# A change to a kernel

A Trainium2 kernel in raw Bass. Each change is traced through the code before it is run; then its result is given, and at the end why.

## The inputs

From the reference program:

~~~python
kernel_name = 'mk_audio_tower_d2_tok_audfeat512_r4_7dc85b'
~~~

The reference program's inputs, by name, type and shape:

~~~text
x: float32 [8, 64, 750]
L0_tok_weight: float32 [128, 64, 9]
L0_tok_bias: float32 [128]
L0_attn_Wq: float32 [128, 64]
L0_attn_bq: float32 [64]
L0_attn_Wk: float32 [128, 64]
L0_attn_bk: float32 [64]
L0_attn_Wv: float32 [128, 128]
L0_attn_bv: float32 [128]
L0_attn_gamma: float32 [128]
L0_attn_beta: float32 [128]
L0_ffn_Wr: float32 [128, 8]
L0_ffn_W1: float32 [8, 128, 512]
L0_ffn_b1: float32 [8, 512]
L0_ffn_W2: float32 [8, 512, 128]
L0_ffn_b2: float32 [8, 128]
L1_attn_Wq: float32 [128, 128]
L1_attn_bq: float32 [128]
L1_attn_Wk: float32 [128, 128]
L1_attn_bk: float32 [128]
L1_attn_Wv: float32 [128, 128]
L1_attn_bv: float32 [128]
L1_attn_Wo: float32 [128, 128]
L1_attn_bo: float32 [128]
L1_ffn_Wr: float32 [128, 8]
L1_ffn_br: float32 [8]
L1_ffn_W1: float32 [8, 128, 512]
L1_ffn_b1: float32 [8, 512]
L1_ffn_W2: float32 [8, 512, 128]
L1_ffn_b2: float32 [8, 128]
~~~

## The kernel

This version passes the check below. Parts that the changes do not touch are left out, as marked.

~~~python
from contextlib import ExitStack
import concourse.bass as bass
import concourse.mybir as mybir
import numpy as np
F32, BF16, FP16 = mybir.dt.float32, mybir.dt.bfloat16, mybir.dt.float16
I32 = mybir.dt.int32
ALU = mybir.AluOpType
ACT = mybir.ActivationFunctionType
AX = mybir.AxisListType
class Tensors:
    pass
BATCH, C_IN, SEQ = 8, 64, 750
D = 128
# ... lines 14 to 16 left out
TILES = SEQ // TILE
PAIRS = TILES // 2
HALF = SEQ // 2
TOKENS = BATCH * SEQ
# ... lines 21 to 24 left out
EXPERTS = 8
CAPACITY = 1024
CHUNKS = 16
REGION = 6144
ROW1 = 2 * D + 1
NO_TOKEN = 8191
MAX_TILES = TOKENS // 128 + EXPERTS
STEPS_OF_GROUP = 12
# ... lines 33 to 37 left out
F_TILES = HIDDEN // 128
# ... lines 39 to 42 left out
def tile_layout(rows):
    return rows.rearrange("(i p) d -> p i d", p=TILE)
def constants(nc, ctx):
    T = Tensors()
    T.resid = ctx.enter_context(nc.sbuf_tensor("resid", [TILE, ALL_TILES, D], F32))
    T.ident = ctx.enter_context(nc.sbuf_tensor("ident", [128, 128], F32))
    T.ident16 = ctx.enter_context(nc.sbuf_tensor("ident16", [128, 128], BF16))
    T.minus_half = ctx.enter_context(nc.sbuf_tensor("minus_half", [128, 8], F32))
    T.expert_start = ctx.enter_context(nc.sbuf_tensor("expert_start", [128, 1], I32))
    T.partition = ctx.enter_context(nc.sbuf_tensor("partition", [128, 1], I32))
    T.chunk_of = ctx.enter_context(nc.sbuf_tensor("chunk_of", [128, 1], I32))
    T.start_of = ctx.enter_context(nc.sbuf_tensor("start_of", [128, EXPERTS], F32))
    T.steps = ctx.enter_context(nc.sbuf_tensor("steps", [128, HALF + 1], FP16))
# ... lines 56 to 74 stand in the diff
    sp.dma_start(T.resid[:, n * TILES:(n + 1) * TILES, :],
                 rows[n * SEQ:(n + 1) * SEQ, :].rearrange("(p i) d -> p i d", i=TILES)).then_inc(semaphore, 16)
def late_weights(nc, ctx, T):
    def sb(name, shape):
        return ctx.enter_context(nc.sbuf_tensor(name, shape, F32))
    T.wq_sb, T.wk_sb, T.wv_sb = sb("d_w_q", [D, D]), sb("d_w_k", [D, D]), sb("d_w_v", [D, D + EXPERTS])
    T.bq_sb, T.bk_sb = sb("d_b_q", [D, 1]), sb("d_b_k", [D, 1])
    T.bv_sb, T.bo_sb = sb("d_b_v", [TILE, D]), sb("d_b_o", [TILE, D])
    T.wo_sb = sb("d_w_o", [D, D + EXPERTS])
    T.wr_sb = sb("d_w_r", [D, EXPERTS])
    T.br_sb = sb("d_b_r", [TILE, EXPERTS])
    T.w1_sb = sb("experts_w1", [D, EXPERTS, ROW_W1])
    T.w2_sb = sb("experts_w2", [128, EXPERTS * F_TILES * D])
# ... lines 88 to 93 stand in the diff
                     (T.bv_sb[:], a1["bv"].partition_broadcast(TILE)), (T.bo_sb[:], a1["bo"].partition_broadcast(TILE)),
                     (T.br_sb[:], f1["br"].partition_broadcast(TILE)), (T.wr_sb[:], f1["Wr"]),
                     (T.b2_sb[:], f1["b2"].rearrange("e d -> (e d)").partition_broadcast(128)),
                     (T.w1_sb[:], f1["W1"].rearrange("e p f -> p e f")),
                     (T.w2_sb[:].rearrange("p (e f d) -> p e f d", e=EXPERTS, f=F_TILES),
                      f1["W2"].rearrange("e (f p) d -> p e f d", p=128))):
        sp.dma_start(dst, src).then_inc(T.weights_loaded, 16)
def prepare(nc, T):
    with ExitStack() as ctx:
        filled = ctx.enter_context(nc.semaphore("filled"))
        made = ctx.enter_context(nc.semaphore("identities_made"))
        block = ctx.enter_context(nc.Block())
        @block.gpsimd
        def _(pool):
            pool.memset(T.zeros[:], 0.0).then_inc(filled, 1)
            pool.memset(T.blank[:], 0.0).then_inc(filled, 1)
            pool.memset(T.minus_half[:], -0.5).then_inc(made, 1)
            pool.wait_ge(filled, 2)
            for m in (T.ident, T.ident16):
# ... lines 113 to 123 stand in the diff
            dve.tensor_scalar(T.center[:], T.ident[:], -1.0 / D, None, ALU.add)
            dve.tensor_scalar(T.expert_start[:], T.partition[:], CHUNK_BITS, CAPACITY_BITS,
                              ALU.logical_shift_right, ALU.logical_shift_left)
# ... lines 127 to 133 stand in the diff
        def sem(name):
            return ctx.enter_context(nc.semaphore(name))
# ... lines 136 to 171 left out
        mv2 = sb("mv2", [TILE, TILES, 2])
        ve2 = sb("ve2", [TILE, TILES])
        rs2 = sb("rs2", [TILE, TILES])
# ... lines 175 to 178 left out
        ps = ctx.enter_context(nc.psum_tensor("ps", [128, 8, 512], F32))
# ... lines 180 to 222 left out
        def _(sp):
# ... lines 224 to 238 left out
            def step(b, has_make, has_attend, has_close):
                if has_make:
# ... lines 241 to 244 left out
                if has_close:
                    c = b - 1
                    row, tile = sp.snap(SEQ * c), sp.snap(TILES * c)
                    sp.wait_ge(x2_ready, PAIRS * (c + 1))
                    sp.dma_start(tile_layout(x2_rows[bass.ds(row, SEQ), :]), x2[:]).then_inc(x2_stored, 16)
                    sp.dma_start(tile_layout(h2_rows[bass.ds(row, SEQ), :]),
                                 T.resid[:, bass.ds(tile, TILES), :]).then_inc(h2_stored, 16)
# ... lines 252 to 257 stand in the diff
            step(BATCH - 2, True, True, True)
            step(BATCH - 1, False, True, True)
# ... lines 260 to 264 left out
        def _(pe):
            def make(b, n):
# ... lines 267 to 270 left out
                if n < 3:
                    if n == 0:
                        pe.wait_ge(x_loaded, 32 * (b + 1))
                    for i in (2 * n, 2 * n + 1):
                        for m in range(TAP_PAIRS):
                            at = TILE * i + 2 * m
                            mm = pe.matmul(bank[0:TILE, D * (i % 2):D * (i % 2) + D], xpad[:, at:at + TILE],
                                           w_conv[:, m, :], start=(m == 0), stop=(m == TAP_PAIRS - 1))
                elif n < 6:
                    g = n - 3
                    pe.wait_ge(xn_ready, PAIRS * b + g + 1)
                    for i in (2 * g, 2 * g + 1):
                        mm = pe.transpose(bank[:, 128 * (i % 2):128 * (i % 2) + TILE], xn[:, i, :], T.ident[0:TILE, 0:TILE])
                else:
                    h = n - 6
                    mm = pe.matmul(bank[:, 0:HALF], w_qk[:], xnT[:, h * HALF:(h + 1) * HALF], start=True, stop=True)
                mm.then_inc(make_done, 1)
            def close(b, n):
                wait(pe, close_read, CLOSES * b + min(n, 3))
                if n < 3:
                    pe.wait_ge(x2_ready, PAIRS * b + n + 1)
                    for i in (2 * n, 2 * n + 1):
                        mm = pe.transpose(ps_close[:, 128 * (i % 2):128 * (i % 2) + TILE], x2[:, i, :], T.ident[0:TILE, 0:TILE])
# ... lines 294 to 593 left out
def select_tokens(nc, T, logits_rows, x2_rows):
    with ExitStack() as ctx:
        def sb(name, shape, dt=F32):
            return ctx.enter_context(nc.sbuf_tensor(name, shape, dt))
        def sem(name):
            return ctx.enter_context(nc.semaphore(name))
# ... lines 600 to 610 left out
        before = sb("chunks_before", [128, EXPERTS, CHUNKS])
# ... lines 612 to 625 left out
        zeros = sb("p_zeros", [128, HALF])
        rank = sb("rank", [128, HALF])
        chosen = sb("chosen", [128, HALF])
        table = sb("p_table", [128, HALF + 1])
# ... lines 630 to 635 left out
        ps = ctx.enter_context(nc.psum_tensor("p_ps", [128, 8, 512], F32))
# ... lines 637 to 643 left out
        counted = sem("counted")
# ... lines 645 to 781 left out
def experts_by_token_choice(nc, T, x2_rows, h2_rows, w1, b1, w2, b2):
    GROUP = 4
    GROUPS = EXPERTS * CAPACITY // (GROUP * 128)
    RING = 4
    LOOK_AHEAD = 3
    PER_EXPERT = GROUPS // EXPERTS
    with ExitStack() as ctx:
        def sb(name, shape, dt=F32):
            return ctx.enter_context(nc.sbuf_tensor(name, shape, dt))
        def sem(name):
            return ctx.enter_context(nc.semaphore(name))
# ... lines 793 to 806 left out
        ps = ctx.enter_context(nc.psum_tensor("c_ps", [128, 8, 512], F32))
# ... lines 808 to 845 left out
            def scatter(G):
                if G and G % PER_EXPERT == 0:
                    for last in range(G - PER_EXPERT, G):
                        pool.wait_ge(scattered[last % RING], 64 * (last // RING + 1))
                pool.wait_ge(y_scaled, G + 1)
                for i in range(GROUP):
                    pool.indirect_dma_start(
                        out=h2_rows[:, :], out_offset=bass.IndirectOffsetOnAxis(ap=ids_out[:, G % RING, i:i + 1], axis=0),
                        in_=ys[:, G % RING, i, :], in_offset=None, compute_op=ALU.add).then_inc(scattered[G % RING], 16)
# ... lines 855 to 923 left out
        def _(dve):
# ... lines 925 to 928 left out
            def find(G):
                r = G % RING
                for i in range(GROUP):
# ... lines 932 to 938 left out
                    dve.scalar_tensor_tensor(ids[:, r, i:i + 1], ps_look[:, i % 2, HALF:HALF + 1], float(HALF),
                                             count[:, i % 2:i % 2 + 1], ALU.mult, ALU.add).then_inc(ids_ready, 1)
            def scale(G):
# ... lines 942 to 944 left out
                dve.tensor_tensor(ysum[:], ps_y[:, G % 2, :].rearrange("p (i d) -> p i d", d=D),
                                  b2_sb[e % 2][:, :].unsqueeze(1).to_broadcast([128, GROUP, D]), ALU.add).then_inc(y_read, 1)
# ... lines 947 to 949 left out
                dve.tensor_tensor(ys[:, r], ysum[:], xs[:, r, :, D + e:D + e + 1].to_broadcast([128, GROUP, D]),
                                  ALU.mult).then_inc(y_scaled, 1)
            for G in range(GROUPS + LOOK_AHEAD):
                if G < GROUPS:
                    if G % PER_EXPERT == 0:
                        reach(G // PER_EXPERT)
# ... lines 956 to 995 stand in the diff
    def sem(name):
        return ctx.enter_context(nc.semaphore(name))
    STEPS = 2 * STEPS_OF_GROUP
    GROUP_HEADS = HEADS // 2
# ... lines 1000 to 1003 left out
    PIECES_AT = {0: (("W0", 2),), 1: (("T0", 0),), 2: (("T1", 0),), 3: (("Q0", 0),), 4: (("Q0", 1),), 5: (("Q1", 0),),
                 6: (("Q1", 1),), 7: (("K0", 0),), 8: (("K0", 1),), 9: (("K1", 0),), 10: (("K1", 1),), 11: (("C0", 0),),
# ... lines 1006 to 1013 stand in the diff
    xnT = sb("d_xnT", [D, SEQ])
# ... lines 1015 to 1023 left out
    rows = sb("d_rows", [TILE, TILES, ROW1])
# ... lines 1025 to 1031 left out
    mv1, mv2 = sb("d_mv1", [TILE, TILES, 2]), sb("d_mv2", [TILE, TILES, 2])
    ve1, ve2 = sb("d_ve1", [TILE, TILES]), sb("d_ve2", [TILE, TILES])
    rs1, rs2 = sb("d_rs1", [TILE, TILES]), sb("d_rs2", [TILE, TILES])
# ... lines 1035 to 1039 left out
    filled = sb("d_filled", [128, H + 1, EXPERTS])
    place_f = sb("d_place_f", [TILE, H])
    place = sb("d_place", [TILE, TILES], I32)
    region_i = sb("d_region_i", [128, EXPERTS], I32)
    backwards_i = sb("d_backwards_i", [TILE, EXPERTS], I32)
# ... lines 1045 to 1050 stand in the diff
    high_ready, middle_ready = sem("d_high_ready"), sem("d_middle_ready")
    zeroed, consts = sem("d_zeroed"), sem("d_consts")
# ... lines 1053 to 1056 left out
    std_ready, rows_ready = sem("d_std_ready"), sem("d_rows_ready")
# ... lines 1058 to 1061 left out
    v_ready = sem("d_v_ready")
    scores_done, weights_ready = sem("d_scores_done"), sem("d_weights_ready")
# ... lines 1064 to 1070 stand in the diff
    def wait(eng, semaphore, value):
        if not isinstance(value, int) or value > 0:
            eng.wait_ge(semaphore, value)
    def shown(b):
        return b + 1 < BATCH, b + 2 < BATCH, b >= 1
    def side_products():
        numbers = {}
        names = [(0, name) for name in FIRST]
        for b in range(BATCH - 1):
            names += [(b + 1, name) for name in MAKES]
            names += [(b - 1, name) for name in ("C0", "W1") if b]
# ... lines 1082 to 1094 left out
    def store_split(eng, b, which):
        for g in range(2):
            wait(eng, stack_loaded[g], 96 * b)
        eng.wait_ge(split_ready[which], b + 1)
        eng.dma_start((split_q, split_k)[which].rearrange("s r t -> r s t"), parts[:, which]).then_inc(split_stored[which], 16)
    def load_stack(eng, b, which, g):
        eng.wait_ge(split_stored[which], 16 * (b + 1))
        wait(eng, scores_done, 2 * (STEPS * (b - 1) + STEPS_OF_GROUP * (g + 1)))
        heads = slice(GROUP_HEADS * g, GROUP_HEADS * (g + 1))
        to, stored, firsts = ((qs, split_q, (0, 0, 0)), (ks, split_k, (0, 1, 2)))[which]
        stored_rows = stored.rearrange("s (r h) t -> (s r) h t", h=HEADS)
        R = HEAD_D
# ... lines 1107 to 1119 stand in the diff
        for which in range(2):
            load_stack(sp, 0, which, 1)
        for n in range(2, BATCH):
            load_residual(sp, T, h3_rows, n, h3_loaded[2])
        for b in range(1, BATCH):
            for which in range(2):
                store_split(sp, b, which)
# ... lines 1127 to 1134 stand in the diff
                end = min(c + 32, columns)
                mm = pe.matmul(out[c:end], lhsT[:, c:end], rhs, tile_position=(0, c), **flags)
            return mm
# ... lines 1138 to 1140 left out
        def turn(b, n):
            bank = begin(b, f"T{n}")
            pe.wait_ge(xn_ready, 2 * b + n + 1)
            for i in range(H):
                mm = pe.transpose(bank[:, 128 * i:128 * i + TILE], xn[:, H * n + i, :], T.ident[0:TILE, 0:TILE])
            mm.then_inc(side_done, 1)
        def project(b, name, lo, hi):
            bank = begin(b, name)
            w, h = {"Q": T.wq_sb, "K": T.wk_sb}[name[0]], int(name[1])
            mm = by_blocks(bank[:, lo:hi], w[:], xnT[:, h * HALF + lo:h * HALF + hi], D, start=True, stop=True)
            if hi == HALF:
                mm.then_inc(side_done, 1)
        def value_tile(b, n, i):
            bank = begin(b, f"V{n}")
            at = TILE * (H * n + i)
            mm = by_blocks(bank[0:TILE, WIDE * i:WIDE * i + WIDE], xnT[:, at:at + TILE], T.wv_sb[:], TILE,
                           start=True, stop=True)
            if i == H - 1:
                mm.then_inc(side_done, 1)
        def output_tile(b, half, i):
            bank = begin(b, f"W{half}")
            pe.wait_ge(ao_ready, 2 * b + half + 1)
            at = HALF * half + TILE * i
            mm = by_blocks(bank[0:TILE, WIDE * i:WIDE * i + WIDE], ao[:, at:at + TILE], T.wo_sb[:], TILE,
                           start=True, stop=True)
            if i == H - 1:
                mm.then_inc(side_done, 1)
        def counts(b, half):
            bank = begin(b, f"C{half}")
            pe.wait_ge(chosen_ready, 2 * b + half + 1)
            which = chosen[:].rearrange("p i e -> p (i e)")
            pe.matmul(bank[0:TILE, 0:H * EXPERTS], earlier[:], which, start=True, stop=True)
            pe.matmul(bank[:, 64:64 + H * EXPERTS], ones[:], which, start=True, stop=True).then_inc(side_done, 1)
        def beside(b, s):
            has_make, _, has_close = shown(b)
            for name, piece in (PIECES_AT[s] if has_make else LAST_PIECES_AT.get(s, ())):
                kind, n = name[0], int(name[1])
                if kind == "T":
                    turn(b + 1, n)
                if kind in "QK":
# ... lines 1181 to 1188 stand in the diff
                    output_tile(b if s > 0 else b - 1, 0, piece)
        def scores(b, s, u):
# ... lines 1191 to 1193 left out
            wait(pe, weights_ready, 2 * (STEPS * b + s) + u - 1)
            for j in range(2):
                head = GROUP_HEADS * g + 2 * u + j
                mm = by_blocks(ps_scores[u][:, j, :], ks[:, head, i * TILE:(i + 1) * TILE],
                               qs[:, head, half * HALF:(half + 1) * HALF], TILE, start=True, stop=True)
            mm.then_inc(scores_done, 1)
        def values(b, s, u):
            g, half, i = s // STEPS_OF_GROUP, s % STEPS_OF_GROUP // TILES, s % TILES
            begins = g == 0 and i == 0
            if u == 0:
# ... lines 1204 to 1207 left out
                pe.wait_ge(weights_ready, 2 * (STEPS * b + s) + 2)
# ... lines 1209 to 1213 left out
            for j in range(GROUP_HEADS):
                mm = pe.matmul(ps_ao[half][32 * j:32 * j + 32, columns], v_wide[:, i, GROUP_HEADS * g + j, :],
                               weights[:, s % WEIGHT_RING, j, columns], start=begins,
                               stop=(g == 1 and i == TILES - 1 and u == 1), tile_position=(0, 32 * j))
            if u == 1 or begins:
                mm.then_inc(av_done, 1)
# ... lines 1220 to 1232 left out
        pe.transpose(ps[:, 1, 0:D], T.wo_sb[:, 0:D], T.ident[:]).then_inc(route_done, 1)
        pe.transpose(ps[:, 2, 0:TILE], T.bo_sb[:], T.ident[0:TILE, 0:TILE]).then_inc(route_done, 1)
# ... lines 1235 to 1240 left out
        for name in FIRST:
            kind, n = name[0], int(name[1])
            if kind == "T":
                turn(0, n)
            if kind in "KQ":
                project(0, name, 0, HALF)
            if kind == "V":
# ... lines 1248 to 1251 left out
            scores(0, 0, u)
        for b in range(BATCH):
# ... lines 1254 to 1262 stand in the diff
            act.wait_ge(side_done, side[0, name] + 1)
            act.activation(parts[:, which, (0, 2)[which], h * HALF:(h + 1) * HALF], side_bank(0, name)[:, 0:HALF], ACT.Identity,
# ... lines 1265 to 1268 left out
        def step(b):
            for s in range(STEPS):
                n = STEPS * b + s
# ... lines 1272 to 1275 left out
        for n, (to, src) in enumerate(((wo_turned[:], ps[:, 1, 0:D]), (bo_turned[:], ps[:, 2, 0:TILE]),
                                       (T.wv_sb[:, D:WIDE], ps[:, 3, 0:EXPERTS]), (T.wo_sb[:, D:WIDE], ps[:, 4, 0:EXPERTS]),
                                       (bo_route[:], ps[0:TILE, 5, 0:EXPERTS]))):
# ... lines 1279 to 1286 left out
        first_middle(0)
        store_split(act, 0, 0)
# ... lines 1289 to 1296 stand in the diff
        pool.iota(region_i[:], pattern=[[REGION, EXPERTS]], base=0, channel_multiplier=0).then_inc(consts, 1)
        pool.iota(backwards_i[:], pattern=[[-1, EXPERTS]], base=EXPERTS, channel_multiplier=0).then_inc(consts, 1)
        pool.iota(token_i[:], pattern=[[1, TILES]], base=0, channel_multiplier=TILES).then_inc(consts, 1)
        pool.wait_ge(zeroed, 2)
        pool.affine_select(out=earlier[:], in_=ones[:, 0:TILE], compare_op=ALU.is_gt, fill=0.0, base=0,
                           pattern=[[1, TILE]], channel_multiplier=-1).then_inc(consts, 1)
        def half_of(ap, half):
            return ap[:, H * half:H * half + H]
        def add_bias(b, half):
            wait(pool, h4_ready, 2 * (b - 1) + half + 1)
            pool.tensor_tensor(half_of(hb, half), T.resid[:, bass.ds(TILES * b + H * half, H), :],
                               T.bo_sb[:, :].unsqueeze(1).to_broadcast([TILE, H, D]), ALU.add).then_inc(hb_ready, 1)
        def close_rsqrt(b, half):
# ... lines 1310 to 1319 stand in the diff
            pool.wait_ge(rs1_done, b + 1)
            pool.tensor_tensor(std[:, b % 2, :], ve1[:], rs1[:], ALU.mult).then_inc(std_ready, 1)
        def prepare_norm(b):
            pool.wait_ge(side_done, side[b - 1, "T1"] + 1)
            for t in range(TILES):
                norm = pool.tensor_scalar(xn[:, t, :], T.resid[:, TILES * b + t, :], mv1[:, t, 0:1], rs1[:, t:t + 1],
                                          ALU.subtract, ALU.mult)
                if t % H == H - 1:
                    norm.then_inc(xn_ready, 1)
        def scatter(b, half, tiles=range(H)):
            pool.wait_ge(place_ready, 2 * b + half + 1)
            pool.wait_ge(rows_ready, 2 * b + half + 1)
            for t in tiles:
                i = H * half + t
                pool.indirect_dma_start(
                    out=moe_rows[:, :], out_offset=bass.IndirectOffsetOnAxis(ap=place[:, i:i + 1], axis=0),
# ... lines 1336 to 1349 stand in the diff
                prepare_norm(b + 2)
            add_bias(b, 1)
            if has_close:
                scatter(b - 1, 1)
        prepare_rsqrt(0)
        pool.wait_ge(T.weights_loaded, 16 * T.LOADS)
        pool.wait_ge(h3_loaded[0], 16)
# ... lines 1357 to 1369 stand in the diff
            return T.resid[:, bass.ds(n, 1), :].rearrange("p a d -> p (a d)")
# ... lines 1371 to 1390 left out
        def take_projected(b, name):
# ... lines 1392 to 1398 left out
            dve.scalar_tensor_tensor(rest[:, which, columns], bank[:, 0:HALF], bias, high, ALU.add, ALU.subtract).then_inc(side_read, 1)
# ... lines 1400 to 1436 left out
        def take_ao(b, half):
            dve.wait_ge(av_done, STEPS * b + STEPS_OF_GROUP + TILES * (half + 1))
            wait(dve, side_done, side[b - 1, f"W{half}"] + 1 if b else 0)
            dve.tensor_copy(ao[:, half * HALF:(half + 1) * HALF], ps_ao[half]).then_inc(ao_ready, 1)
# ... lines 1441 to 1473 left out
        def choose(b, half):
            wide = [TILE, H, EXPERTS]
            dve.wait_ge(rs2_done, 2 * b + half + 1)
            for t in range(H):
                dve.scalar_tensor_tensor(logits[:, t, :], route[:, half, t, :], rs2[:, H * half + t:H * half + t + 1], T.br_sb[:],
                                         ALU.mult, ALU.add)
            dve.drain()
            dve.tensor_reduce(best[:], logits[:], AX.X, ALU.max)
            dve.drain()
            dve.tensor_tensor(first[:], logits[:], best[:, :].unsqueeze(2).to_broadcast(wide), ALU.is_equal)
            dve.drain()
            dve.tensor_tensor(first[:], first[:], backwards[:, :].unsqueeze(1).to_broadcast(wide), ALU.mult)
            dve.drain()
            dve.tensor_reduce(best[:], first[:], AX.X, ALU.max)
            dve.drain()
            dve.tensor_tensor(chosen[:], first[:], best[:, :].unsqueeze(2).to_broadcast(wide), ALU.is_equal)\
                .then_inc(chosen_ready, 1)
        def step(b):
            _, has_prepare, has_close = shown(b)
            for s in range(STEPS):
# ... lines 1494 to 1526 left out
                if has_prepare and s == 13:
                    if b == 0:
                        dve.wait_ge(h3_loaded[2], 16 * (BATCH - 2))
# ... lines 1530 to 1543 stand in the diff
            take_ao(b, 0)
# ... lines 1545 to 1559 stand in the diff
        dve.wait_ge(h3_loaded[0], 16)
        prepare_stats(0)
# ... lines 1562 to 1575 left out
        for g in range(2):
            widen_v(0, g)
# ... lines 1578 to 1590 stand in the diff
def experts_by_router(nc, ctx, T, ps, attention, moe_rows, w1_sb, w2_sb, b2_sb, out_rows):
    RING = 6
    TURNS = MAX_TILES // RING
    assert TURNS * RING == MAX_TILES
    def sb(name, shape, dt=F32):
        return ctx.enter_context(nc.sbuf_tensor(name, shape, dt))
    def sem(name):
        return ctx.enter_context(nc.semaphore(name))
    rows = [sb(f"e_rows_{r}", [128, ROW1]) for r in range(RING)]
# ... lines 1600 to 1602 left out
    base = [sb(f"e_base_{n}", [128, D]) for n in range(2)]
    out = [sb(f"e_out_{r}", [128, D]) for r in range(RING)]
    token = [sb(f"e_token_{r}", [128, 1], I32) for r in range(RING)]
# ... lines 1606 to 1616 left out
    S = Tensors()
    def wait(eng, semaphore, value):
        if not isinstance(value, int) or value > 0:
            eng.wait_ge(semaphore, value)
    def turns(eng, turn):
        turn(0, True, False)
        with eng.Fori(1, TURNS - 1) as it:
# ... lines 1624 to 1637 stand in the diff
        turns(sp, turn)
    def gpsimd(pool):
        out_next = pool.alloc_register("out_next")
        pool.reg_mov(out_next, 1)
        def turn(it, first, last):
            for r in range(RING):
# ... lines 1644 to 1646 left out
                pool.indirect_dma_start(
                    out=out_rows[:, :], out_offset=bass.IndirectOffsetOnAxis(ap=token[r][:], axis=0),
# ... lines 1649 to 1652 left out
    def tensor(pe):
        def turn_x(it, r):
# ... lines 1655 to 1657 left out
            pe.transpose(ps_x[r % 2], rows[r][:, 0:D], T.ident[:]).then_inc(x_done, 1)
        def hidden(it, r):
# ... lines 1660 to 1664 left out
            for f in range(F_TILES):
                mm = pe.matmul(ps_h[r % 2][f], w1_now[r % 2][:, 128 * f:128 * f + 128], xT[r % 2][:], start=True, stop=True)
            mm.then_inc(h_done, 1)
# ... lines 1668 to 1688 left out
    def scalar(act):
# ... lines 1690 to 1712 left out
        act.wait_ge(attention.table_ready, 1)
# ... lines 1714 to 1717 left out
    def vector(dve):
# ... lines 1719 to 1725 left out
            step.then_inc(hT_ready[0], 1)
        def begin(it, r, e):
            j = RING * it + r
            wait(dve, out_ready, j - 1)
            wait(dve, stored[r], 16 * it)
            dve.tensor_copy(token[r][:], rows[r][:, 2 * D:ROW1])
            dve.tensor_tensor(base[r % 2][:], rows[r][:, D:2 * D], b2_sb[:, bass.ds(e * D, D)], ALU.add).then_inc(base_ready, 1)
        def finish(it, r):
            j = RING * it + r
            dve.wait_ge(base_ready, j + 1)
            dve.wait_ge(y_done, j + 1)
            dve.tensor_tensor(out[r][:], ps_y[r % 2], base[r % 2][:], ALU.add).then_inc(out_ready, 1)
# ... lines 1738 to 1746 left out
    S.sync, S.tensor, S.scalar, S.gpsimd, S.vector = sync, tensor, scalar, gpsimd, vector
    return S
def second_layer(nc, T, h3_rows, split_q, split_k, moe_rows, out_rows):
    with ExitStack() as ctx:
        ps = ctx.enter_context(nc.psum_tensor("d_ps", [128, 8, 512], F32))
        attention = sigmoid_attention(nc, ctx, T, ps, h3_rows, split_q, split_k, moe_rows)
        experts = experts_by_router(nc, ctx, T, ps, attention, moe_rows, T.w1_sb, T.w2_sb, T.b2_sb, out_rows)
        block = ctx.enter_context(nc.Block())
        @block.sync
        def _(sp):
# ... lines 1757 to 1759 left out
        def _(pe):
# ... lines 1761 to 1763 left out
        def _(act):
# ... lines 1765 to 1767 left out
        def _(pool):
# ... lines 1769 to 1771 left out
        def _(dve):
            attention.vector(dve)
            experts.vector(dve)
def build(nc, x, conv_w, conv_b, a0, f0, a1, f1, out_rows):
    def scratch(name, shape, dt=F32):
        return nc.dram_tensor(name, shape, dt, kind="Internal").ap()
    x2_rows = scratch("x2_rows", [TOKENS, ROW0])
    residual_rows = scratch("residual_rows", [TOKENS, D])
    logits_rows = scratch("logits_rows", [EXPERTS, TOKENS])
    split_q = scratch("split_q", [PARTS, D, SEQ], BF16)
    split_k = scratch("split_k", [PARTS, D, SEQ], BF16)
    moe_rows = scratch("moe_rows", [EXPERTS * REGION + 128, ROW1])
    with ExitStack() as ctx:
        T = constants(nc, ctx)
# ... lines 1786 to 1792 stand in the diff
def by_head_dimension(w):
    return np.ascontiguousarray(w.reshape(-1, HEADS, HEAD_D).transpose(0, 2, 1).reshape(-1, D))
# ... lines 1795 to 1823 left out
~~~

## The check

Each version is built for the chip and then run in the instruction-level simulator with its race detector on. The run must end, and the outputs must be finite and agree with the reference within bounds. A version can fail by a data race, a semaphore race, a deadlock, NaN or inf, wrong values, a read of memory that it has not written, or a refusal by the build. The simulator fills memory that was never written with NaN and refuses most reads of bytes that still belong to an earlier tile. The race detector takes semaphore waits and drains, with what follows from them, as order. Queue order serves between TensorE's matmuls and transposes, except in the row-tile case below; on another engine it does not order a compute instruction's write after an earlier compute instruction's read, whatever the distance. It also counts as data races, when nothing orders them, two engines on one PSUM bank and 32-partition quadrant, reads included; two matmuls from different row tiles of one tiling mode into one bank and quadrant; and two Pool instructions in which different Q7 cores both read or both write the same 16 partitions, the cores being counted from each operand's start partition. A wait on an engine's compute instruction covers its earlier compute instructions. Most reads of SBUF or PSUM bytes last written under another tensor's name are refused, padding included.

## Change 1, to the kernel above

~~~diff
--- before.py
+++ after.py
@@ -56,19 +56,10 @@
     T.slot_row = ctx.enter_context(nc.sbuf_tensor("slot_row", [128, CAPACITY], F32))
     T.slot_col = ctx.enter_context(nc.sbuf_tensor("slot_col", [128, EXPERTS * SLOT_TILES], F32))
     T.blank = ctx.enter_context(nc.sbuf_tensor("blank", [128, ROW1], F32))
-    T.ends = ctx.enter_context(nc.sbuf_tensor("ends", [1, EXPERTS], I32))
     T.zeros = ctx.enter_context(nc.sbuf_tensor("zeros", [128, 128], F32))
     T.center = ctx.enter_context(nc.sbuf_tensor("center", [128, 128], F32))
-    def row(name, width, dt=F32):
-        return ctx.enter_context(nc.sbuf_tensor(f"table_{name}", [1, width], dt))
-    T.region_i, T.region = row("region_i", EXPERTS, I32), row("region", EXPERTS)
-    T.tile_i, T.tile_f = row("tile_i", MAX_TILES, I32), row("tile_f", MAX_TILES)
-    T.ends_f, T.tiles, T.tiles_to = row("ends_f", EXPERTS), row("tiles", EXPERTS), row("tiles_to", EXPERTS)
-    T.tiles_i = row("tiles_i", EXPERTS, I32)
-    T.passed = ctx.enter_context(nc.sbuf_tensor("table_passed", [1, MAX_TILES, EXPERTS], F32))
-    T.passed_tiles = ctx.enter_context(nc.sbuf_tensor("table_passed_tiles", [1, MAX_TILES, EXPERTS], F32))
-    T.expert_f, T.before_f, T.row_f = row("expert_f", MAX_TILES), row("before_f", MAX_TILES), row("row_f", MAX_TILES)
-    T.expert_of, T.row_of = row("expert_of", MAX_TILES, I32), row("row_of", MAX_TILES, I32)
+    T.tile_table = ctx.enter_context(nc.sbuf_tensor("tile_table", [1, 2, MAX_TILES], I32))
+    T.blanks_stored = ctx.enter_context(nc.semaphore("blanks_stored"))
     T.h3_loaded = [ctx.enter_context(nc.semaphore(f"h3_loaded_{n}")) for n in range(3)]
     return T
 def load_residual(sp, T, rows, n, semaphore):
@@ -88,6 +79,9 @@
     T.b2_sb = sb("e_b2", [128, EXPERTS * D])
     T.weights_loaded = ctx.enter_context(nc.semaphore("late_weights_loaded"))
     T.LOADS = 13
+def store_blanks(sp, T, moe_rows):
+    for e in range(EXPERTS + 1):
+        sp.dma_start(moe_rows[e * REGION:e * REGION + 128, :], T.blank[:]).then_inc(T.blanks_stored, 16)
 def load_late_weights(nc, sp, T, a1, f1):
     for dst, src in ((T.wq_sb[:], a1["Wq"]), (T.wk_sb[:], a1["Wk"]), (T.wv_sb[:, 0:D], a1["Wv"]), (T.wo_sb[:, 0:D], a1["Wo"]),
                      (T.bq_sb[:], a1["bq"]), (T.bk_sb[:], a1["bk"]),
@@ -113,11 +107,9 @@
                 pool.affine_select(out=m[:], in_=T.zeros[:], compare_op=ALU.not_equal, fill=1.0, base=0,
                                    pattern=[[-1, 128]], channel_multiplier=1).then_inc(made, 1)
             pool.memset(T.blank[:, 2 * D:ROW1], float(NO_TOKEN)).then_inc(filled, 1)
-            pool.iota(T.region_i[:], pattern=[[REGION, EXPERTS]], base=0, channel_multiplier=0).then_inc(filled, 1)
-            pool.iota(T.tile_i[:], pattern=[[1, MAX_TILES]], base=0, channel_multiplier=0).then_inc(filled, 1)
             pool.iota(T.partition[:], pattern=[[0, 1]], base=0, channel_multiplier=1).then_inc(made, 1)
             pool.wait_ge(made, 4)
-            pool.wait_ge(filled, 5)
+            pool.wait_ge(filled, 3)
         @block.vector
         def _(dve):
             dve.wait_ge(made, 4)
@@ -127,7 +119,7 @@
             dve.tensor_scalar(T.chunk_of[:], T.partition[:], CHUNKS - 1, None, ALU.bitwise_and)
             dve.drain()
 def conv_and_causal_attention(nc, T, x, conv_w, conv_b, wq, bq, wk, bk, wv, bv, gamma, beta, wr,
-                              h2_rows, x2_rows, logits_rows, a1, f1):
+                              h2_rows, x2_rows, logits_rows, a1, f1, moe_rows):
     with ExitStack() as ctx:
         def sb(name, shape, dt=F32):
             return ctx.enter_context(nc.sbuf_tensor(name, shape, dt))
@@ -252,6 +244,7 @@
             step(-1, True, False, False)
             step(0, True, True, False)
             load_late_weights(nc, sp, T, a1, f1)
+            store_blanks(sp, T, moe_rows)
             step(1, True, True, True)
             with sp.Fori(2, BATCH - 2) as b:
                 step(b, True, True, True)
@@ -956,40 +949,6 @@
                     find(G)
                 if G >= LOOK_AHEAD:
                     scale(G - LOOK_AHEAD)
-def tile_table(dve, T, table_ready):
-    dve.tensor_copy(T.region[:], T.region_i[:])
-    dve.tensor_copy(T.tile_f[:], T.tile_i[:])
-    dve.drain()
-    dve.tensor_copy(T.ends_f[:], T.ends[:])
-    dve.drain()
-    dve.tensor_tensor(T.tiles[:], T.ends_f[:], T.region[:], ALU.subtract)
-    dve.drain()
-    dve.tensor_scalar(T.tiles_i[:], T.tiles[:], 127.0, None, ALU.add)
-    dve.drain()
-    dve.tensor_scalar(T.tiles_i[:], T.tiles_i[:], 7, None, ALU.logical_shift_right)
-    dve.drain()
-    dve.tensor_copy(T.tiles[:], T.tiles_i[:])
-    dve.drain()
-    dve.tensor_tensor_scan(T.tiles_to[:], T.tiles[:], T.zeros[0:1, 0:EXPERTS], 0.0, ALU.add, ALU.add)
-    dve.drain()
-    wide = [1, MAX_TILES, EXPERTS]
-    dve.tensor_tensor(T.passed[:], T.tiles_to[:, :].unsqueeze(1).to_broadcast(wide),
-                      T.tile_f[:, :].unsqueeze(2).to_broadcast(wide), ALU.is_le)
-    dve.drain()
-    dve.tensor_tensor(T.passed_tiles[:], T.passed[:], T.tiles[:, :].unsqueeze(1).to_broadcast(wide), ALU.mult)
-    dve.tensor_reduce(T.expert_f[:], T.passed[:], AX.X, ALU.add)
-    dve.drain()
-    dve.tensor_reduce(T.before_f[:], T.passed_tiles[:], AX.X, ALU.add)
-    dve.tensor_scalar(T.expert_of[:], T.expert_f[:], float(EXPERTS - 1), None, ALU.min)
-    dve.drain()
-    dve.tensor_tensor(T.row_f[:], T.tile_f[:], T.before_f[:], ALU.subtract)
-    dve.drain()
-    dve.tensor_scalar(T.row_f[:], T.row_f[:], 128.0, None, ALU.mult)
-    dve.drain()
-    dve.scalar_tensor_tensor(T.row_f[:], T.expert_f[:], float(REGION), T.row_f[:], ALU.mult, ALU.add)
-    dve.drain()
-    dve.tensor_scalar(T.row_of[:], T.row_f[:], float(EXPERTS * REGION), None, ALU.min).then_inc(table_ready, 1)
-    dve.drain()
 def sigmoid_attention(nc, ctx, T, ps, h3_rows, split_q, split_k, moe_rows):
     def sb(name, shape, dt=F32):
         return ctx.enter_context(nc.sbuf_tensor(name, shape, dt))
@@ -1006,8 +965,8 @@
                  12: (("W1", 0),), 13: (("W1", 1),), 14: (("W1", 2),), 15: (("V0", 0),), 16: (("V0", 1),),
                  17: (("V0", 2),), 18: (("V1", 0),), 19: (("V1", 1),), 20: (("V1", 2),), 21: (("C1", 0),),
                  22: (("W0", 0),), 23: (("W0", 1),)}
-    LAST_PIECES_AT = {0: (("W0", 2),), 2: (("W1", 0),), 3: (("W1", 1),), 4: (("W1", 2),), 6: (("C0", 0),), 11: (("C1", 0),),
-                      19: (("W0", 0), ("W0", 1)), 20: (("W0", 2),), 23: (("C0", 0),)}
+    LAST_PIECES_AT = {0: (("W0", 2),), 2: (("W1", 0),), 3: (("W1", 1),), 4: (("W1", 2),), 8: (("C0", 0),), 13: (("C1", 0),),
+                      19: (("W0", 0), ("W0", 1), ("W0", 2))}
     WIDE = D + EXPERTS
     H = PAIRS
     xn = sb("d_xn", [TILE, TILES, D])
@@ -1045,6 +1004,12 @@
     token_i = sb("d_token_i", [TILE, TILES], I32)
     earlier = sb("d_earlier", [TILE, TILE], BF16)
     ones = sb("d_ones", [TILE, 128], BF16)
+    def table(name, width=EXPERTS, dt=F32):
+        return sb(f"d_table_{name}", [MAX_TILES, width], dt)
+    region_f, tile_f, tile_rows, next_tile = table("region_f"), table("tile_f", 1), table("tile_rows", 1), table("next_tile", 1)
+    counted, tiles_i, tiles, tiles_to = table("counted"), table("tiles_i", dt=I32), table("tiles"), table("tiles_to")
+    spare, back, passed, before = table("spare"), table("back"), table("passed"), table("before")
+    expert_f, before_f, row_f, of_tile = table("expert_f", 1), table("before_f", 1), table("row_f", 1), table("of_tile", 2)
     ps_scores = [ps[0:TILE, 2 * u:2 * u + 2, 0:HALF] for u in range(2)]
     ps_ao = [ps[:, 4 + m, 0:HALF] for m in range(2)]
     h3_loaded = T.h3_loaded
@@ -1064,7 +1029,7 @@
     av_done, ao_ready = sem("d_av_done"), sem("d_ao_ready")
     hb_ready, h4_ready = sem("d_hb_ready"), sem("d_h4_ready")
     chosen_ready = sem("d_chosen_ready")
-    ends_ready, blanks_stored, table_ready = sem("d_ends_ready"), sem("d_blanks_stored"), sem("d_table_ready")
+    of_tile_ready, table_turned, table_ready = sem("d_of_tile_ready"), sem("d_table_turned"), sem("d_table_ready")
     place_ready = sem("d_place_ready")
     placed = [sem(f"d_placed_{half}") for half in range(2)]
     S = Tensors()
@@ -1107,13 +1072,8 @@
         for at, n, first_part in zip((0, 3, 5), (3, 2, 1), firsts):
             eng.dma_start(to[R * at:R * (at + n), heads, :], stored_rows[R * first_part:R * (first_part + n), heads, :])\
                 .then_inc(stack_loaded[g], 16)
-    def store_blanks(eng, experts):
-        for e in experts:
-            at = eng.value_load(T.ends[0:1, e:e + 1], min_val=0, max_val=EXPERTS * REGION)
-            eng.dma_start(moe_rows[bass.ds(at, 128), :], T.blank[:]).then_inc(blanks_stored, 16)
     def sync(sp):
         load_residual(sp, T, h3_rows, 1, h3_loaded[1])
-        sp.dma_start(moe_rows[EXPERTS * REGION:EXPERTS * REGION + 128, :], T.blank[:]).then_inc(blanks_stored, 16)
         store_split(sp, 0, 1)
         load_stack(sp, 0, 1, 0)
         sp.wait_ge(stack_loaded[0], 96)
@@ -1127,8 +1087,6 @@
             for g in range(2):
                 for which in range(2):
                     load_stack(sp, b, which, g)
-        sp.wait_ge(ends_ready, 1)
-        store_blanks(sp, range(0, EXPERTS, 2))
     def tensor(pe):
         def by_blocks(out, lhsT, rhs, columns, **flags):
             for c in range(0, columns, 32):
@@ -1181,8 +1139,8 @@
                     project(b + 1, name, (0, CUT)[piece], (CUT, HALF)[piece])
                 if kind == "V":
                     value_tile(b + 1, n, piece)
-                if kind == "C" and (has_close or s == STEPS - 1):
-                    counts(b if s == STEPS - 1 else b - 1, n)
+                if kind == "C" and has_close:
+                    counts(b - 1, n)
                 if name == "W1" and has_close:
                     output_tile(b - 1, 1, piece)
                 if name == "W0" and (s > 0 or has_close):
@@ -1254,9 +1212,15 @@
             step(b)
         for u in range(2):
             values(BATCH - 1, STEPS - 1, u)
+        counts(BATCH - 1, 0)
         for i in range(H):
             output_tile(BATCH - 1, 1, i)
         counts(BATCH - 1, 1)
+        pe.wait_ge(of_tile_ready, 1)
+        for n in range(2):
+            mm = pe.matmul(ps[0:1, 0, 64 * n:64 * n + MAX_TILES], of_tile[:, n:n + 1], T.ident[0:MAX_TILES, 0:MAX_TILES],
+                           start=True, stop=True)
+        mm.then_inc(table_turned, 1)
     def scalar(act):
         def first_high(which, h):
             name = "QK"[which] + str(h)
@@ -1289,8 +1253,6 @@
         load_stack(act, 0, 0, 0)
         for b in range(BATCH):
             step(b)
-        act.wait_ge(ends_ready, 1)
-        store_blanks(act, range(1, EXPERTS, 2))
     def gpsimd(pool):
         pool.memset(v_wide[:], 0.0).then_inc(zeroed, 1)
         pool.memset(ones[:], 1.0).then_inc(zeroed, 1)
@@ -1310,10 +1272,11 @@
             pool.wait_ge(ve2_done, 2 * b + half + 1)
             pool.tensor_tensor(half_of(rs2, half), half_of(ve2, half), T.minus_half[0:TILE, 0:H], ALU.pow).then_inc(rs2_done, 1)
             pool.wait_ge(rs2_done, 2 * b + half + 1)
-            for t in range(H * half, H * half + H):
-                norm = pool.tensor_scalar(rows[:, t, 0:D], rows[:, t, D:2 * D], mv2[:, t, 0:1], rs2[:, t:t + 1],
-                                          ALU.subtract, ALU.mult)
-            norm.then_inc(rows_ready, 1)
+            if (b, half) != (BATCH - 1, 1):
+                for t in range(H * half, H * half + H):
+                    norm = pool.tensor_scalar(rows[:, t, 0:D], rows[:, t, D:2 * D], mv2[:, t, 0:1], rs2[:, t:t + 1],
+                                              ALU.subtract, ALU.mult)
+                norm.then_inc(rows_ready, 1)
         def prepare_rsqrt(b):
             pool.wait_ge(ve1_done, b + 1)
             pool.tensor_tensor(rs1[:], ve1[:], T.minus_half[0:TILE, 0:TILES], ALU.pow).then_inc(rs1_done, 1)
@@ -1336,14 +1299,17 @@
                     in_=rows[:, i, :], in_offset=None,
                     bounds_check=EXPERTS * REGION - 1, oob_is_err=False).then_inc(placed[half], 16)
         def step(b):
-            _, has_prepare, has_close = shown(b)
+            has_make, has_prepare, has_close = shown(b)
             if has_close:
                 close_rsqrt(b - 1, 0)
+            if not has_make:
+                close_rsqrt(b - 1, 1)
             if b == 2:
                 pool.wait_ge(h3_loaded[2], 16 * (BATCH - 2))
             add_bias(b, 0)
             if has_close:
                 scatter(b - 1, 0)
+            if has_close and has_make:
                 close_rsqrt(b - 1, 1)
             if has_prepare:
                 prepare_rsqrt(b + 2)
@@ -1357,13 +1323,14 @@
         pool.wait_ge(h3_loaded[1], 16)
         prepare_rsqrt(1)
         prepare_norm(1)
+        pool.wait_ge(T.blanks_stored, 16 * (EXPERTS + 1))
         for b in range(BATCH):
             step(b)
         b = BATCH - 1
         close_rsqrt(b, 0)
-        scatter(b, 0, range(H - 1))
+        scatter(b, 0, range(1))
         close_rsqrt(b, 1)
-        scatter(b, 0, range(H - 1, H))
+        scatter(b, 0, range(1, H))
         scatter(b, 1)
     def vector(dve):
         def resid_tile(n):
@@ -1530,14 +1497,49 @@
                     prepare_stats(b + 2)
                 if s == 19:
                     take_ao(b, 0)
+        def last_norm(b):
+            for t in range(H, TILES):
+                norm = dve.tensor_scalar(rows[:, t, 0:D], rows[:, t, D:2 * D], mv2[:, t, 0:1], rs2[:, t:t + 1],
+                                         ALU.subtract, ALU.mult)
+            norm.then_inc(rows_ready, 1)
+        def tile_table():
+            dve.tensor_tensor(counted[:], filled[0:MAX_TILES, 0, :], region_f[:], ALU.subtract)
+            dve.drain()
+            dve.tensor_scalar(tiles_i[:], counted[:], 127.0, None, ALU.add)
+            dve.drain()
+            dve.tensor_scalar(tiles_i[:], tiles_i[:], 7, None, ALU.logical_shift_right)
+            dve.drain()
+            dve.tensor_copy(tiles[:], tiles_i[:])
+            dve.drain()
+            dve.tensor_tensor_scan(tiles_to[:], tiles[:], T.zeros[0:MAX_TILES, 0:EXPERTS], 0.0, ALU.add, ALU.add)
+            dve.scalar_tensor_tensor(spare[:], tiles[:], 128.0, counted[:], ALU.mult, ALU.subtract)
+            dve.drain()
+            dve.tensor_scalar(passed[:], tiles_to[:], tile_f[:, 0:1], None, ALU.is_le, ALU.add, accum_out=expert_f[:])
+            dve.scalar_tensor_tensor(before[:], tiles_to[:], tile_f[:, 0:1], tiles[:], ALU.is_le, ALU.mult)
+            dve.scalar_tensor_tensor(spare[:], tiles[:], 2.0, spare[:], ALU.is_ge, ALU.mult)
+            dve.drain()
+            dve.scalar_tensor_tensor(back[:], tiles_to[:], next_tile[:, 0:1], spare[:], ALU.is_equal, ALU.mult)
+            dve.scalar_tensor_tensor(row_f[:], expert_f[:], float(REGION), tile_rows[:], ALU.mult, ALU.add)
+            dve.tensor_scalar(of_tile[:, 0:1], expert_f[:], float(EXPERTS - 1), None, ALU.min)
+            dve.drain()
+            dve.scalar_tensor_tensor(before[:], before[:], 128.0, back[:], ALU.mult, ALU.add)
+            dve.drain()
+            dve.tensor_reduce(before_f[:], before[:], AX.X, ALU.add)
+            dve.drain()
+            dve.tensor_tensor(row_f[:], row_f[:], before_f[:], ALU.subtract)
+            dve.drain()
+            dve.tensor_scalar(of_tile[:, 1:2], row_f[:], float(EXPERTS * REGION), None, ALU.min).then_inc(of_tile_ready, 1)
+            dve.wait_ge(table_turned, 1)
+            dve.tensor_copy(T.tile_table[:], ps[0:1, 0, 0:128].rearrange("a (n j) -> a n j", n=2)[:, :, 0:MAX_TILES])\
+                .then_inc(table_ready, 1)
         def last_steps(b):
             take_output(b - 1, 0)
             take_ao(b - 1, 1)
             row_stats(b - 1, 0)
             widen_v(b, 1)
+            choose(b - 1, 0)
             take_output(b - 1, 1)
             row_stats(b - 1, 1)
-            choose(b - 1, 0)
             place_rows(b - 1, 0)
             choose(b - 1, 1)
             place_rows(b - 1, 1)
@@ -1545,15 +1547,20 @@
             take_output(b, 0)
             row_stats(b, 0)
             choose(b, 0)
+            take_ao(b, 1)
             place_rows(b, 0)
-            take_ao(b, 1)
             take_output(b, 1)
             row_stats(b, 1)
             choose(b, 1)
+            last_norm(b)
             place_rows(b, 1)
         dve.wait_ge(consts, 4)
         dve.wait_ge(zeroed, 2)
         dve.tensor_copy(filled[:, 0, :], region_i[:])
+        dve.tensor_copy(region_f[:], region_i[0:MAX_TILES, :])
+        dve.tensor_copy(tile_f[:], T.partition[0:MAX_TILES, :])
+        dve.tensor_scalar(next_tile[:], T.partition[0:MAX_TILES, :], 1.0, None, ALU.add)
+        dve.tensor_scalar(tile_rows[:], T.partition[0:MAX_TILES, :], 128.0, None, ALU.mult)
         dve.tensor_copy(backwards[:], backwards_i[:])
         dve.tensor_scalar(rows[:, :, 2 * D], token_i[:], 1.0, float(-SEQ), ALU.mult, ALU.add)
         dve.wait_ge(T.weights_loaded, 16 * T.LOADS)
@@ -1578,13 +1585,10 @@
         for b in range(BATCH - 1):
             step(b)
         last_steps(BATCH - 1)
-        dve.drain()
-        dve.tensor_copy(T.ends[:], filled[0:1, 0, :]).then_inc(ends_ready, 1)
-        tile_table(dve, T, table_ready)
+        tile_table()
     def rows_placed(sp):
         for half in range(2):
             sp.wait_ge(placed[half], 16 * H * BATCH)
-        sp.wait_ge(blanks_stored, 16 * (EXPERTS + 1))
     S.rows_placed, S.table_ready = rows_placed, table_ready
     S.sync, S.tensor, S.scalar, S.gpsimd, S.vector = sync, tensor, scalar, gpsimd, vector
     return S
@@ -1624,14 +1628,14 @@
             turn(it, False, False)
         turn(TURNS - 1, False, True)
     def expert(eng, j):
-        return eng.value_load(T.expert_of[0:1, bass.ds(j, 1)], min_val=0, max_val=EXPERTS - 1)
+        return eng.value_load(T.tile_table[0:1, 0, bass.ds(j, 1)], min_val=0, max_val=EXPERTS - 1)
     def sync(sp):
         sp.wait_ge(attention.table_ready, 1)
         attention.rows_placed(sp)
         def turn(it, first, last):
             for r in range(RING):
                 j = RING * it + r
-                at = sp.value_load(T.row_of[0:1, bass.ds(j, 1)], min_val=0, max_val=EXPERTS * REGION)
+                at = sp.value_load(T.tile_table[0:1, 1, bass.ds(j, 1)], min_val=0, max_val=EXPERTS * REGION)
                 src = moe_rows[bass.ds(at, 128), :]
                 wait(sp, out_ready, j - RING + 1)
                 sp.dma_start(rows[r][:], src).then_inc(rows_loaded[r], 16)
@@ -1786,7 +1790,8 @@
         late_weights(nc, ctx, T)
         prepare(nc, T)
         conv_and_causal_attention(nc, T, x, conv_w, conv_b, a0["Wq"], a0["bq"], a0["Wk"], a0["bk"], a0["Wv"], a0["bv"],
-                                  a0["gamma"], a0["beta"], f0["Wr"], residual_rows, x2_rows[:, 0:D], logits_rows, a1, f1)
+                                  a0["gamma"], a0["beta"], f0["Wr"], residual_rows, x2_rows[:, 0:D], logits_rows, a1, f1,
+                                  moe_rows)
         select_tokens(nc, T, logits_rows, x2_rows)
         experts_by_token_choice(nc, T, x2_rows, residual_rows, f0["W1"], f0["b1"], f0["W2"], f0["b2"])
         second_layer(nc, T, residual_rows, split_q, split_k, moe_rows, out_rows)
~~~

### Trace

1. Hunks in order.
 - `constants`: the `T.ends` and `table_*` rows go. `T.tile_table` [1, 2, MAX_TILES] I32 and semaphore `T.blanks_stored` come in.
 - `store_blanks` becomes a module function with nine stores of `T.blank` into `moe_rows`.
 - `prepare`: two iotas go, and the `filled` wait drops from 5 to 3.
 - The conv function takes `moe_rows`, and SP calls `store_blanks` after the late weights.
 - The old `tile_table` goes. `LAST_PIECES_AT` moves C0, C1 and W0.
 - New `d_table_*` tiles appear on MAX_TILES partitions, with semaphores `of_tile_ready` and `table_turned`.
 - SP and ACT lose the late blank stores.
 - PE: `counts(BATCH - 1, 0)` moves after the loop, and two matmuls into bank 0 follow.
 - Pool: the last norm is skipped, `close_rsqrt(b - 1, 1)` comes earlier in the last step, there is a blanks wait, and the last scatter is split differently.
 - DVE: `last_norm`, a new `tile_table`, a reordered `last_steps`, and start-up constants. The final drain goes.
 - Router: `expert` and `at` are loaded from `T.tile_table`.

2. Sizes: TOKENS = 6000, so MAX_TILES = 46 + 8 = 54, and 9 turns of 6 cover them. The matmul uses `of_tile[:, n:n + 1]` as [54, 1] and an F32 identity [54, 54], giving [1, 54] at columns 0 and 64 of bank 0. This is legal. The second `start=True` clears bits and not data, as the Trainium skill's PSUM page states, and nothing accumulates afterwards.

3. `prepare`: `filled` receives zeros, blank and the NO_TOKEN column, which is 3. `made` receives `minus_half`, two identities and `partition`, which is 4. Both counts match. `T.partition` is written before any later block reads it.

4. Blanks. Stores go to rows e*6144 to e*6144 + 127 for e = 0..8. The last ends at 49280, which is the height of `moe_rows`. Nine stores add 144, and Pool waits `16 * (EXPERTS + 1)` = 144 before any scatter. A scattered row therefore lands after its blank. SP no longer waits for the blanks itself, but it waits for `placed`, and those DMAs were issued after Pool's wait. Order follows.

5. Does a tile read unwritten DRAM now that no blanks sit at an expert's end? Take a count c = 300. `tiles` = (300 + 127) >> 7 = 3, and `spare` = 384 - 300 = 84, kept because 3 >= 2. The last tile has `tiles_to == next_tile`, so `back` = 84. Its row is base + 256 - 84 = base + 172, and it ends at base + 300. For c = 100, `tiles` = 1, `spare` becomes 0, and rows 100..127 are the initial blanks. For c = 0 there is no tile, and the zero `spare` adds nothing where its `tiles_to` equals a neighbour's. Past the end, `expert_f` = 8 and the row is at least 49152. The min caps it at 49152, the blank region, with expert 7. All reads are written.

6. The overlap makes tokens of the last two tiles of an expert run twice. Both write the same values to the same rows of `out_rows`. Does anything order these two indirect DMAs? They use different ring slots. Pool's waits at lines 1644 to 1646 are left out. The DMA page says DMAs on one queue are not ordered. Values are equal either way, since both tiles use the same weights and the same base row. Whether the detector resolves the indices of an indirect scatter is not shown. The previous version's several scatters into `moe_rows[:, :]` run without waits between them, so a whole-tensor reading is excluded, but a per-row reading is not. This remains a risk.

7. Table arithmetic on DVE. Each dependent pair has a drain: `counted`, `tiles_i`, shift, copy, scan, then three independent operations. `spare` is written beside the scan, which only reads `tiles` and `T.zeros`. `expert_f` comes from `accum_out` and is read after a drain. `before` and `row_f` are updated element for element in place. All numbers stay below 2^24.

8. First read of `filled[0:MAX_TILES, 0, :]`. The old code had a drain between `place_rows(b, 1)` and this read, and it is gone. The end of `place_rows` is in left-out lines. If it ends with an undrained write of `filled[:, 0, :]`, the read races; if a drain follows that write, it does not. All partitions carry the counts, because `counts` multiplies by `ones` into `bank[:, 64:...]`. The printed lines do not settle the drain.

9. Bank 0: its earlier user is `ps_scores[0]`, read by ACT. PE passed the last `weights_ready` wait in `values`, so ACT's reads are finished. DVE reads after `table_turned`. The router's PE transposes need rows that SP loads only after `table_ready`, which comes after the copy. The final drain after `table_ready` is also gone. DVE's own load of `T.tile_table` sits in left-out lines, so whether it waits on `table_ready` cannot be read, though scalar and sync print such waits.

10. PE order of side products. Last step: W0(6) third piece at s=0, W1(6) at 2 to 4, C0(6) at 8, C1(6) at 13, W0(7) at 19, then C0(7), W1(7), C1(7). The old order was the same, so the `side` numbers hold.

11. Can the last step deadlock? Pool runs `close_rsqrt(6, 0)`, then `close_rsqrt(6, 1)`, which wants `ve2_done` 14. DVE reaches `row_stats(6, 1)` after `choose(6, 0)`, which needs `rs2_done` 13 from Pool's first call, and after `take_output(6, 1)`, which needs W1(6) and an `hb` half that Pool added in step 6. Next `place_rows(6, 0)` needs C0 at s=8, whose `chosen_ready` 13 is already given. C1 at s=13 wants 14, from `choose(6, 1)`, which needs `rs2_done` 14, already issued. PE stalls at s=19 on `ao_ready` 15. DVE gives it through `take_ao(7, 0)` after `place_rows(6, 1)`. No cycle.

12. Tail. `choose(7, 0)` precedes `take_ao(7, 1)`, and PE's `counts(7, 0)` waits `chosen_ready` 15 and precedes `output_tile(7, 1)`. `place_rows(7, 0)` needs C0(7) only. Pool's `scatter(7, 0, range(1))` needs `place_ready` 15 and `rows_ready` 15, then `close_rsqrt(7, 1)` needs `ve2_done` 16, which DVE supplies after `place_rows(7, 0)`. No cycle. Splitting range(1) and range(1, H) still gives 3 scatters.

13. `rows_ready` now has two incrementers. Could DVE's increment meet Pool's wait for 15? `last_norm` follows `choose(7, 1)`, which waits `rs2_done` 16. Pool raises that only after its wait for 15 in `scatter(7, 0, range(1))`. The sixteenth increment is therefore ordered last. `chosen` is rewritten by `choose(7, 1)` only after `place_rows(7, 0)` consumed C0. The step closes.

14. `last_norm` writes `rows[:, 3:6, 0:D]`, last read by the scatter DMAs of batch 6. `take_output(7, 1)` rewrites the other half of the same rows, so it must already be behind those DMAs, though its wait is left out. Its pointer scalars are both F32.

15. Weighing: waits, counts and arithmetic close. The riskiest new access is the doubly written output rows, followed by the `filled` read. Neither is shown to fail, and the equal values keep the result right. The blank stores, the other novelty, close on `pool.wait_ge(T.blanks_stored, 16 * (EXPERTS + 1))`. The forecast is a pass, with a data race as the main alternative.

Verdict before the run: it passes the check (chance of passing: 63 in 100).

### Result

The version failed with a data race.

~~~text
RaceCondition: Single-core race (core 0)
WRITE(out) without proper synchronization with prior op WRITE(out) that updates e_stored_0 to 32, but this WRITE only waited on e_stored_0 >= 16. Both are SDMA packets (numbered per (queue, engine) ring, over the whole run, in the order their producers registered them): prior is packet #182 on SWDGE queue 0 (qPoolDynamic) engine 7; current is packet #183 on SWDGE queue 0 (qPoolDynamic) engine 0: different SDMA engines of one queue, and nothing but a waited semaphore orders packets across engines. Remedy: wait the earlier DMA's semaphore before issuing the later one, or keep every packet of one [cut]
Prior Instruction I-13655 :  PL DMACopy out=[dt.float32@out_set:[[128, 6000], [1, 128]]] in=[dt.float32@e_out_0_set:[[128, 128], [1, 128]], dt.int32@e_token_0_set:[[1, 128], [1, 1]], R[Pool_val_5999_13653]] queue=qPoolDynamic mode=Copy oob_is_err=False cce_op=AluOpType.bypass single_packet=False ant_dge_precooked=False  update:S[e_stored_0]+=16
Current Instruction I-13660 :  PL DMACopy out=[dt.float32@out_set:[[128, 6000], [1, 128]]] in=[dt.float32@e_out_1_set:[[128, 128], [1, 128]], dt.int32@e_token_1_set:[[1, 128], [1, 1]], R[Pool_val_5999_13658]] queue=qPoolDynamic mode=Copy oob_is_err=False cce_op=AluOpType.bypass single_packet=False ant_dge_precooked=False  update:S[e_stored_1]+=16
~~~

## Trying a fix

Step 6 found this fault. I-13655 writes `e_out_0` in the second turn (`e_stored_0` to 32, tile 6); I-13660 writes `e_out_1`, tile 7, with only 16 waited for. Overlap joins only consecutive tiles, so each scatter must wait for the one before.

~~~diff
--- before.py
+++ after.py
@@ -1646,4 +1646,5 @@
         def turn(it, first, last):
             for r in range(RING):
+                wait(pool, stored[(r - 1) % RING], 16 * (it + 1) if r else 16 * it)
                 j = RING * it + r
                 pool.wait_ge(out_ready, j + 1 if isinstance(j, int) else out_next)
~~~

Each scatter now issues after the full count of the previous one: `16 * (it + 1)` within a turn, `16 * it` across the turn boundary, nothing for tile 0. Pool raises these counts itself, later increments follow the wait, and no cycle arises. The risks are the loop register expression on Pool and a fault later in the router. The `filled` read was already passed at run time, so it weighs little. Chance of passing: 88 in 100.

The patched version passed the check.

The run confirms that ordering each scatter after its predecessor ends the race; the patched version was not run on a chip. It cures the fault but adds more order than needed: the scatters of non-overlapping tiles wait too. The try's "each scatter must wait" holds only for an expert's last tile where it is shifted back. The try also says that the two instructions write `e_out_0` and `e_out_1`; by the message these are the sources, and both instructions write `out`. Alternatively, `store_blanks` could fill whole regions, with its awaited count raised to match, and `tile_table` could leave the last tile unshifted; that was not run.

## Why change 1 failed

As the message puts it, nothing but a waited semaphore orders packets across SDMA engines; the Trainium skill's DMA page agrees that one queue does not order them. Before the change an expert's tiles started 128 rows apart and took no row twice, so no wait between neighbours was needed. The change moves an expert's last tile back by `spare` rows, so its scatter writes again some rows of `out_rows` that the scatter before it writes, and nothing orders the two.

By the code both writes carry the same row's result from the same weights, so either order should leave valid output. On a chip the race looks harmless (not run); the checker objects.

The trace in hindsight. Step 6 found the pair: "Both write the same values to the same rows of `out_rows`". It saw that the DMA page gives no order, then left it as a risk. Step 15 discounted it because "the equal values keep the result right". That assumes the race detector excuses equal values. The check fails a version for a data race and makes no exception for equal values.

Step 6 also held that the detector's handling of scatter indices was unshown. Its own observation, that earlier scatters passed unwaited, suits per-row tracking: those went to distinct rows of `moe_rows`. The printed `wait(dve, stored[r], 16 * it)` guards slot reuse six tiles later, not the neighbouring tile, so the overlap should have decided the forecast.

The trace's second suspicion, step 8's read of `filled[0:MAX_TILES, 0, :]`, remains in the patched version and raised nothing there.

To carry over. When a change makes two tiles cover the same rows, check that their scatters are ordered, for instance by a waited completion semaphore, or that the repeated rows are dropped. Equal values do not excuse an unordered double write in this check.
